# A change to a kernel

A Trainium2 kernel in raw Bass. Each change is traced through the code before it is run; then its result is given, and at the end why.

## The inputs

From the reference program:

~~~python
kernel_name = 'mk_perceiver_d2_seqx_r4_5b85a5'
~~~

The reference program's inputs, by name, type and shape:

~~~text
x: float32 [64, 64, 256]
ctx_1024: float32 [64, 256, 256]
mask_BxS2_ik0: int32 [64, 256]
L0_xattn_Wq: float32 [256, 256]
L0_xattn_bq: float32 [256]
L0_xattn_Wk: float32 [256, 256]
L0_xattn_bk: float32 [256]
L0_xattn_Wv: float32 [256, 256]
L0_xattn_bv: float32 [256]
L0_xattn_Wo: float32 [256, 256]
L0_xattn_bo: float32 [256]
L0_attn_context: float32 [2, 512, 192]
L0_attn_Wq: float32 [256, 1024]
L0_attn_Wk: float32 [192, 1024]
L0_attn_Wv: float32 [192, 1024]
L0_attn_Wout: float32 [1024, 256]
L0_attn_bout: float32 [256]
L0_ffn_ew: float32 [6, 3]
L0_ffn_act_w: float32 [6]
L0_ffn_We: float32 [20, 256, 256]
L0_ffn_be: float32 [20, 256]
L0_ffn_Wq: float32 [6, 256, 256]
L0_ffn_Wk: float32 [6, 256, 256]
L0_ffn_Wv: float32 [6, 256, 256]
L0_ffn_Wo: float32 [6, 256, 256]
L0_ffn_ln_g: float32 [256]
L0_ffn_ln_b: float32 [256]
L1_attn_A: float32 [16]
L1_attn_W_b: float32 [16, 256]
L1_attn_b_b: float32 [16]
L1_attn_W_c: float32 [256, 16]
L1_attn_b_c: float32 [256]
L1_attn_D: float32 [256]
L1_attn_W_t: float32 [1, 256]
L1_attn_b_t: float32 [1]
L1_attn_W_o: float32 [256, 256]
L1_attn_b_o: float32 [256]
L1_ffn_W_fc: float32 [1024, 256]
L1_ffn_b_fc: float32 [1024]
L1_ffn_A_fc: float32 [16, 256]
L1_ffn_B_fc: float32 [1024, 16]
L1_ffn_W_proj: float32 [256, 1024]
L1_ffn_b_proj: float32 [256]
L1_ffn_A_proj: float32 [16, 1024]
L1_ffn_B_proj: float32 [256, 16]
~~~

## The kernel

This version passes the check below. Parts that the changes do not touch are left out, as marked.

~~~python
from contextlib import ExitStack
import concourse.bass as bass
from concourse import mybir
F32 = mybir.dt.float32
I32 = mybir.dt.int32
ALU = mybir.AluOpType
ACT = mybir.ActivationFunctionType
AX = mybir.AxisListType
RMAX = bass.bass_isa.ReduceOp.max
P = 128
B, S, D = 64, 64, 256
TOK = B * S
CTX = 256
DH = D // P
BLK = 512
SUB = BLK // P
NBLK = TOK // BLK
LN_EPS = 1e-5
CELL_EPS = 1e-6
def rows(start, size):
    return bass.ds(start, size)
class Memory:
# ... lines 23 to 25 left out
    def sb(self, name, shape, dt=F32):
        return self.ctx.enter_context(self.nc.sbuf_tensor(f"{self.stage}_{name}", shape, dt))
    def ps(self, name, shape):
        return self.ctx.enter_context(self.nc.psum_tensor(f"{self.stage}_{name}", shape, F32))
    def sem(self, name):
        self.sems.append(self.nc.alloc_semaphore(f"{self.stage}_{name}"))
        return self.sems[-1]
# ... lines 33 to 52 left out
    def __init__(self, mem, const, bank_pair, name="", eps="eps"):
        self.ident, self.mhalf, self.eps = const["ident"], const["mhalf"], const[eps]
# ... lines 55 to 66 left out
        self.turned = mem.sem(name + "turned")
        self.turn_copied = mem.sem(name + "turn_copied")
# ... lines 69 to 113 left out
class FfnWeights:
# ... lines 115 to 117 left out
    HI, LO = 0, 1
    NAMES = ("fc", "proj")
    def __init__(self, mem, const, W_fc, b_fc, A_fc, B_fc, W_proj, b_proj, A_proj, B_proj):
        F32R = mybir.dt.float32r
        self.ident = const["ident"]
        self.sources = (W_fc, b_fc, A_fc, B_fc, W_proj, b_proj, A_proj, B_proj)
        F, R = W_fc.shape[0], A_fc.shape[0]
        FT = F // P
# ... lines 126 to 132 left out
        self.wT = {"fc": mem.sb("wT_fc", [P, DH, F]), "proj": mem.sb("wT_proj", [P, FT, D])}
        self.fc_bias_rows = mem.sb("fc_bias_rows", [FT, P])
        self.fc_bias = mem.sb("fc_bias", [P, FT])
        self.out_bias = mem.sb("out_bias", [P, D])
# ... lines 137 to 139 left out
        self.scale = mem.sb("scale", [P, 2])
        self.inv_scale = mem.sb("inv_scale", [P, 2])
        self.w_split = {"fc": mem.sb("ws_fc", [P, 2, DH, F], F32R), "proj": mem.sb("ws_proj", [P, 2, FT, D], F32R)}
        self.w_loaded = {name: mem.sem(f"w_loaded_{name}") for name in self.NAMES}
# ... lines 144 to 166 left out
        FT, wq, wT = self.FT, self.wq, self.wT
# ... lines 168 to 178 left out
        wT, lora_a, lora_bT, w_split = self.wT, self.lora_a, self.lora_bT, self.w_split
# ... lines 180 to 219 left out
        src, q = self.flat(self.w[self.NAMES[m]]), self.flat(self.wq[self.NAMES[m]])
# ... lines 221 to 232 left out
        src, q = self.flat(self.w[self.NAMES[m]]), self.flat(self.wq[self.NAMES[m]])
# ... lines 234 to 287 left out
def stage_masked_attention(nc, mem, const, x_in, ctx_in, mask_in, W_q, b_q, W_k, b_k, W_v, b_v, W_o, b_o, x_out):
    HEADS, DIM = 16, 16
    HALF_HEADS = P // DIM
    PAIRS = HEADS // 2
    KT = CTX // P
    UNITS = TOK // P
    STEPS = PAIRS
    PER_BATCH = STEPS // 2
    ROW, ROWS = 4, 2 * DIM
    GROUPS = 2 * DH
    SCALE = DIM ** -0.5
    SHUT = 1e20 * SCALE
# ... lines 300 to 309 stand in the diff
    bias_rows = mem.sb("bias_rows", [3 * DH, P])
    bias = mem.sb("bias", [P, 3, DH])
    out_bias = mem.sb("out_bias", [P, D])
    head_mask = mem.sb("head_mask", [P, HALF_HEADS])
    x_ln = mem.sb("x_ln", [P, 2, D])
    x_res = mem.sb("x_res", [P, 2, D])
    ctx_sb = mem.sb("ctx", [P, 2, 2, KT, D])
    mask_sb = mem.sb("mask", [P, 2, 2 * CTX], I32)
# ... lines 318 to 325 left out
    xn = mem.sb("xn", [P, D])
    xnT = mem.sb("xnT", [P, DH, P])
    w_kv = mem.sb("w_kv", [P, 2, 2, DH, D], F32R)
    ctxT = mem.sb("ctxT", [P, 2, DH, 2 * CTX], F32R)
# ... lines 330 to 342 stand in the diff
    w_copied = mem.sem("w_copied")
    w_hi = mem.sem("w_hi")
    w_lo = mem.sem("w_lo")
    pool_set = mem.sem("pool_set")
    x_loaded = [mem.sem(f"x_loaded{i}") for i in range(2)]
    res_loaded = [mem.sem(f"res_loaded{i}") for i in range(2)]
    ctx_loaded = [mem.sem(f"ctx_loaded{i}") for i in range(2)]
# ... lines 350 to 359 left out
    q_copied = mem.sem("q_copied")
    q_hi = mem.sem("q_hi")
    q_spread = mem.sem("q_spread")
    k_hi = mem.sem("k_hi")
# ... lines 364 to 378 stand in the diff
    y_mm = mem.sem("y_mm")
    bias_added = mem.sem("bias_added")
    y_ready = mem.sem("y_ready")
    y_stored = [mem.sem(f"y_stored{i}") for i in range(2)]
    block = mem.block()
    W_LOADS = 8
    Q, K, V, O = range(4)
    VALUE, SUM = 0, 1
    def units(eng, body):
        body(0, 0, True, False)
        body(1, 1, False, False)
        with eng.Fori(1, UNITS // 2 - 1) as i:
            for k in range(2):
                body(i * 2 + k, k, False, False)
        body(UNITS - 2, 0, False, False)
        body(UNITS - 1, 1, False, True)
    def later(u):
        return not isinstance(u, int) or u >= 2
    def positive(u):
        return not isinstance(u, int) or u >= 1
    def has_second(u):
# ... lines 400 to 405 stand in the diff
            sp.dma_start(w_raw[:, n], w.rearrange("(t p) i -> p t i", p=P)).then_inc(w_loaded, 16)
# ... lines 407 to 432 stand in the diff
        pool.wait_ge(pool_set, 1)
        pool.affine_select(out=head_mask[:, :], in_=head_mask[:, :], compare_op=ALU.is_ge, fill=0.0, base=0,
                           pattern=[[-DIM, HALF_HEADS]], channel_multiplier=1).then_inc(pool_set, 1)
# ... lines 436 to 442 stand in the diff
            pool.wait_ge(eps_added, u + 1)
            pool.tensor_tensor(rstd[:, :], var_eps[:, :], mhalf[:, 0:1], ALU.pow).then_inc(rstd_ready, 1)
        def normalise(u, k):
            if positive(u):
                pool.wait_ge(in_turned, u * 3 - 2)
            pool.wait_ge(rstd_ready, u + 1)
            pool.tensor_tensor(pool_cell[:, k:k + 1], mhalf[:, 0:1], mhalf[:, 0:1], ALU.add)
            pool.tensor_scalar(xn[:, :], x_ln[:, k, :], mean_var[:, 0:1], rstd[:, :], ALU.subtract, ALU.mult).then_inc(xn_ready, 1)
        def read_mask(u, k):
# ... lines 452 to 455 left out
            for b in range(2):
                ins = pool.tensor_scalar(shut[:, k, b].rearrange("p t r -> p r t"),
                                         mask_sb[:, k, b * CTX:(b + 1) * CTX].rearrange("p (r t) -> p r t", t=KT), 0.0, SHUT,
                                         ALU.is_equal, ALU.mult)
            ins.then_inc(shut_ready, 1)
        def spread(u, k):
            for part, there in ((HI, q_hi), (LO, q_copied)):
                pool.wait_ge(there, u + 1)
# ... lines 464 to 490 stand in the diff
        pool.wait_ge(prep_step, 1)
        spread(0, 0)
# ... lines 493 to 501 stand in the diff
        for n in range(4):
            for ih in range(DH):
# ... lines 504 to 510 stand in the diff
            if positive(v_):
                pe.wait_ge(v_copied, v_ * 2 - 1)
            for h in range(DH):
                mm = pe.transpose(ring[1][:, h * P:(h + 1) * P], xn[:, h * P:(h + 1) * P], ident[:, :])
            mm.then_inc(in_turned, 1)
        def turn_ctx(v_, k, h):
# ... lines 517 to 525 left out
        def project_q(v_):
            pe.wait_ge(in_copied, v_ * 3 + 3)
            for oh in range(DH):
                for ih in range(DH):
                    mm = pe.matmul(ring[1][:, oh * P:(oh + 1) * P], wT[:, Q, ih, oh * P:(oh + 1) * P], xnT[:, ih, :],
                                   start=(ih == 0), stop=(ih == DH - 1))
            mm.then_inc(q_ready, 1)
        def project_k(v_, oh):
            if oh == 1:
                pe.wait_ge(q_copied, v_ + 1)
            for i, (a, b) in enumerate(PASSES):
                for ih in range(DH):
                    mm = pe.matmul(ring[oh][:, :], w_kv[:, 0, a, ih, oh * P:(oh + 1) * P], ctxT[:, b, ih, :],
                                   start=(i == 0 and ih == 0), stop=(i == 2 and ih == DH - 1))
            mm.then_inc(k_ready, 1)
        def project_v(v_, b, behind_output):
            pe.wait_ge(k_copied, v_ * 2 + 2)
            if behind_output is not None:
                pe.wait_ge(y_ready, behind_output)
            dst = ring[1 - b]
            for t in range(KT):
                for i, (part_c, part_w) in enumerate(PASSES):
                    for ih in range(DH):
                        mm = pe.matmul(dst[:, t * D:(t + 1) * D], ctxT[:, part_c, ih, (b * KT + t) * P:(b * KT + t + 1) * P],
# ... lines 550 to 556 stand in the diff
        def scores(u, k, b):
            if b == 0:
                pe.wait_ge(q_spread, u * 2 + 2)
                pe.wait_ge(k_copied, u * 2 + 2)
            if b == 1 or positive(u):
                pe.wait_ge(min_found, u * STEPS + b * PER_BATCH)
            for hf in range(DH):
                for j, (part_q, part_k) in enumerate(PASSES):
                    for r in range(ROW):
                        here = slice(r * ROWS, (r + 1) * ROWS)
                        mm = pe.matmul(score[r][:, hf * CTX:(hf + 1) * CTX],
# ... lines 568 to 646 stand in the diff
        turn_x(1, 1)
        units(pe, body)
        attend(UNITS - 1, 1, GROUPS - 1)
        pe.wait_ge(y_ready, UNITS - 1)
        project_o(UNITS - 1)
    @block.scalar
    def _(act):
        act.wait_ge(w_turned, 1)
        act.activation(wT[:, Q].rearrange("p h o -> p (h o)"), score[Q][:, :], ACT.Copy, scale=-SCALE).then_inc(w_copied, 1)
        for n in range(1, 4):
# ... lines 657 to 664 stand in the diff
            act.wait_ge(in_turned, v_ * 3 + 1)
            act.activation(xnT[:, :, :].rearrange("p h t -> p (h t)"), ring[1][:, 0:D], ACT.Copy).then_inc(in_copied, 1)
        def copy_ctx(v_, h):
            act.wait_ge(in_turned, v_ * 3 + 2 + h)
            act.activation(ctxT[:, HI, h, :], ring[h][:, :], ACT.Copy).then_inc(ctx_hi, 1)
        def copy_q(v_):
            act.wait_ge(q_ready, v_ + 1)
            if positive(v_):
                act.wait_ge(q_spread, v_ * 2)
            for oh in range(DH):
                ins = act.activation(qT[:, HI, oh].rearrange("p b q -> p (b q)"), ring[1][:, oh * P:(oh + 1) * P], ACT.Identity, bias=bias[:, Q, oh:oh + 1])
            ins.then_inc(q_hi, 1)
        def copy_k(v_, k, oh):
            act.wait_ge(k_ready, v_ * 2 + oh + 1)
# ... lines 679 to 685 stand in the diff
            for i in range(2):
# ... lines 687 to 744 stand in the diff
            act.wait_ge(y_stored[k], 16 * (UNITS // 2))
    @block.vector
    def _(dve):
        def ln_stats(u, k):
            dve.wait_ge(x_loaded[k], loads(u, k))
            dve.bn_stats(stats[:, :], x_ln[:, k, :]).then_inc(stats_ready, 1)
            dve.wait_ge(stats_ready, u + 1)
            if positive(u):
                dve.wait_ge(xn_ready, u)
            dve.memset(cell[:, :], 0.0)
            dve.bn_aggr(mean_var[:, :], stats[:, :]).then_inc(var_ready, 1)
        def find_min(u, k, t):
            g = u * STEPS + t
            b, s = t // PER_BATCH, t % PER_BATCH
            if s == 0:
# ... lines 760 to 766 stand in the diff
                p = s * 2 + i
                ins = dve.tensor_tensor_reduce(prob[:, b, p, :], score[p % ROW][:, p // ROW * CTX:(p // ROW + 1) * CTX],
# ... lines 769 to 779 stand in the diff
            return dve.scalar_tensor_tensor(dst, src, b, hi.bitcast(F32), ALU.add, ALU.subtract)
        def q_lo(v_):
            dve.wait_ge(q_hi, v_ + 1)
            for oh in range(DH):
                lo, hi = (qT[:, part, oh].rearrange("p b q -> p (b q)") for part in (LO, HI))
                ins = low_biased(lo, ring[1][:, oh * P:(oh + 1) * P], bias[:, Q, oh:oh + 1], hi)
            ins.then_inc(q_copied, 1)
        def k_lo(v_, k, oh):
            dve.wait_ge(k_hi, v_ * DH + oh + 1)
            low_biased(kT[:, k, LO, oh, :], ring[oh][:, :], bias[:, K, oh:oh + 1], kT[:, k, HI, oh, :]).then_inc(k_copied, 1)
# ... lines 790 to 847 stand in the diff
        for h in range(DH):
            ctx_lo(0, h)
# ... lines 850 to 865 stand in the diff
    KEYS = context.shape[0] * context.shape[1]
    HEADS, DIM = W_q.shape[1] // P, P
    KB = KEYS // P
    CP, CT = CD // 2, 2
    SHARP = 1.5 * DIM ** -0.5
    HALF = BLK // 2
    UNITS = HEADS * NBLK
    POOL_BIASES = NBLK - SUB
    FIRST_QUERY, FIRST_SCORES = 2, (4, 5)
    W_LOADS = 4 * 16
    KV = 4
    HI, LO = 0, 1
    PASSES = ((HI, HI), (HI, LO), (LO, HI))
    F32R = mybir.dt.float32r
    F16 = mybir.dt.float16
    LIFT = 15 * 0.6931471805599453
    V_TOP = 2.0 ** 14
    ident = const["ident"]
# ... lines 884 to 893 left out
    out_bias = mem.sb("out_bias", [P, D])
# ... lines 895 to 903 left out
    inv_sum = mem.sb("inv_sum", [P, 2, SUB])
    prob = mem.sb("prob", [P, 2, KEYS])
    parts = mem.sb("parts", [P, 2, 2, KEYS], F16)
    probT = mem.sb("probT", [P, 2, 2, 2, 2, KB, P], F16)
    top = mem.sb("top", [P, 2])
    all_top = mem.sb("all_top", [2, 1])
    top_row = parts[0:2, 0, 0, 0:2 * P].bitcast(F32)
    bound = mem.sb("bound", [P, 1])
    v_down = mem.sb("v_down", [P, 1])
    v_up = mem.sb("v_up", [P, 1])
    oT = mem.sb("oT", [P, 2, 2, HALF], F32R)
# ... lines 915 to 925 left out
    w_loaded = [mem.sem(f"w_loaded{i}") for i in range(2)]
# ... lines 927 to 949 left out
    exp_done = mem.sem("exp_done")
    inv_ready = mem.sem("inv_ready")
    part_hi = mem.sem("part_hi")
    part_lo = mem.sem("part_lo")
    turned = [[mem.sem(f"turned{part}{s}") for s in range(SUB)] for part in range(2)]
    w_v_loaded = mem.sem("w_v_loaded")
    top_set = mem.sem("top_set")
    top_found = mem.sem("top_found")
    top_turned = mem.sem("top_turned")
    top_spread = mem.sem("top_spread")
    top_shared = mem.sem("top_shared")
    v_scaled = mem.sem("v_scaled")
# ... lines 962 to 966 left out
    y_stored = mem.sem("y_stored")
# ... lines 968 to 1014 left out
        def turn_probs(u, u_par, s):
            hf = s // 2
            for part, made in ((HI, part_hi), (LO, part_lo)):
                sp.wait_ge(made, u * SUB + s + 1)
                if u >= 1:
                    sp.wait_ge(turned[part][s], u * 16)
                    sp.wait_ge(pv_ready, u * 2 - 1 + hf)
                sp.dma_start_transpose(out=probT[:, u_par, hf, s % 2, part], in_=parts[:, s % 2, part, :]).then_inc(turned[part][s], 16)
# ... lines 1023 to 1052 left out
        def add_bias(n):
            pool.wait_ge(xn_ready, n + 1)
            x = x_all[:, n * SUB:(n + 1) * SUB, :]
            pool.tensor_tensor(x, x, out_bias[:, :].unsqueeze(1).to_broadcast([P, SUB, D]), ALU.add).then_inc(bias_added, 1)
# ... lines 1057 to 1061 left out
        def take_rest(u, s):
            pool.wait_ge(part_hi, u * SUB + s + 1)
            if s >= 2:
                pool.wait_ge(turned[LO][s - 2], u * 16 + 16)
            elif not isinstance(u, int) or u >= 1:
                pool.wait_ge(turned[LO][s + 2], u * 16)
            pool.tensor_tensor(parts[:, s % 2, LO, :], prob[:, s % 2, :], parts[:, s % 2, HI, :], ALU.subtract).then_inc(part_lo, 1)
# ... lines 1069 to 1092 left out
        def scores(g, par, u_par, s):
            for half in range(KEYS // 512):
                for i, (a, b) in enumerate(PASSES):
                    mm = pe.matmul(score[:, s % 2, half * 512:(half + 1) * 512], qT[:, u_par, a, s * P:(s + 1) * P],
                                   kT[:, par, b, half * 512:(half + 1) * 512], start=(i == 0), stop=(i == 2))
            mm.then_inc(score_ready, 1)
# ... lines 1099 to 1188 left out
        for hf, part in ((0, 1), (1, 0), (1, 1)):
            attend(UNITS - 1, 1, hf, 1, part)
        for hf in range(2):
# ... lines 1192 to 1210 left out
        def exp(u, u_par, s):
            g = u * SUB + s
            act.wait_ge(max_ready, g + 1)
            if not isinstance(g, int) or g >= 2:
                act.wait_ge(part_lo, g - 1)
            act.activation(prob[:, s % 2, :], score[:, s % 2, :], ACT.Exp, bias=neg_max[:, s % 2:s % 2 + 1], scale=SHARP,
                           accum_out=row_sum[:, u_par, s:s + 1]).then_inc(exp_done, 1)
# ... lines 1218 to 1282 left out
        for hf in range(2):
# ... lines 1284 to 1367 left out
        def find_top(m, of):
            dve.tensor_reduce(top[0:of.shape[0], m:m + 1], of, AX.XY, ALU.max, apply_absolute_value=True).then_inc(top_found, 1)
        def spread_top():
            dve.wait_ge(top_turned, 1)
            dve.tensor_reduce(all_top[:, :], misc_ps[0:2, 0:P], AX.X, ALU.max).then_inc(top_spread, 1)
            dve.wait_ge(top_spread, 1)
            dve.tensor_scalar(top_row[:, :], all_top[:, :].to_broadcast([2, P]), 1.0, None, ALU.mult).then_inc(top_spread, 1)
# ... lines 1375 to 1409 left out
        for hf in range(2):
            output_lo(UNITS * 2 - 2 + hf, hf)
            add_output(UNITS * 2 - 2 + hf, hf, NBLK - 1, 1)
def stage_cell(nc, mem, const, x_in, ew, act_w, W_e, b_e, W_q, W_k, W_v, W_o, ln_g, ln_b, x_out):
    NODES, PREV, HEADS = W_q.shape[0], 5, 8
    DIM = D // HEADS
    EDGES = W_e.shape[0]
    ROW = HEADS // DH
    GROUPS = SUB * DH
    SCALE = DIM ** -0.5
    ITER = NBLK // 2
    ident = const["ident"]
# ... lines 1422 to 1431 left out
    HI, LO = 0, 1
    PASSES = ((HI, HI), (HI, LO), (LO, HI))
# ... lines 1434 to 1437 left out
    ring = [mem.ps(f"ring{i}", [P, 512]) for i in range(2)]
# ... lines 1439 to 1457 left out
    x_res = mem.sb("x_res", [P, 2, SUB, D])
# ... lines 1459 to 1461 left out
    prob = mem.sb("prob", [P, 2, ROW, BLK])
    row_max = mem.sb("row_max", [P, ROW, GROUPS])
    row_sum = mem.sb("row_sum", [P, ROW, GROUPS])
    inv_sum = mem.sb("inv_sum", [P, ROW, GROUPS])
    probT = mem.sb("probT", [P, ROW, BLK])
    oT = mem.sb("oT", [P, 2, DH, BLK], F32R)
# ... lines 1468 to 1470 left out
    w_loaded = mem.sem("w_loaded")
# ... lines 1472 to 1495 left out
    res_loaded = [mem.sem(f"res_loaded{i}") for i in range(2)]
# ... lines 1497 to 1501 left out
    exp_done = mem.sem("exp_done")
    summed = mem.sem("summed")
    inv_ready = mem.sem("inv_ready")
# ... lines 1505 to 1508 left out
    y_stored = [mem.sem(f"y_stored{i}") for i in range(2)]
    block = mem.block()
    RAW_EDGE, RAW_W = 0, 3
    W_LOADS = 3
# ... lines 1513 to 1517 left out
        buf, at = (raw_places[0], m) if c % 2 == 0 else (raw_places[1 + m // 4], m % 4)
# ... lines 1519 to 1598 left out
        for X in range(2):
# ... lines 1600 to 1644 left out
        def turn_input(blk, X, banks=score):
# ... lines 1646 to 1659 left out
        def project_k(c, X, halves=range(DH)):
            k_src = node[:, X, :, place(source[c][1])]
            for oh in halves:
                project_rows(score[oh], 1, oh, k_src).then_inc(proj_ready, 1)
        def project_q(use, n, c, X):
            q_src = node[:, X, :, place(source[c][0])]
            for oh in range(DH):
                project_rows(ring_bank(use + oh, n + oh), 0, oh, q_src).then_inc(ring_ready, 1)
# ... lines 1668 to 1837 left out
        def copy_input(proj, X, banks=score):
# ... lines 1839 to 1858 left out
        def exp(a, r, X):
            act.wait_ge(subtracted, a * ROW + r + 1)
            act.activation(prob[:, X, r, :], prob[:, X, r, :], ACT.Exp, scale=SCALE).then_inc(exp_done, 1)
# ... lines 1862 to 1945 left out
        for X in range(2):
# ... lines 1947 to 1955 left out
        def low(dst, src, hi, bias=None):
# ... lines 1957 to 1994 left out
        def input_rest(blk, X, banks=score):
# ... lines 1996 to 2016 left out
        def add_bias(i, X):
            dve.wait_ge(res_loaded[X], (i + 1) * 16)
            dve.tensor_tensor(x_res[:, X], x_res[:, X], b_row[:, :].unsqueeze(1).to_broadcast([P, SUB, D]), ALU.add).then_inc(res_ready, 1)
# ... lines 2020 to 2037 left out
        for part in range(2):
# ... lines 2039 to 2083 left out
    UNITS = TOK // PAIR
    NBUF = 8
    KT = CTX // P
    ident, mhalf = const["ident"], const["mhalf"]
    x_sb = mem.sb("x", [P, NBUF, D])
    ctx_sb = mem.sb("ctx", [P, NBUF, 2, KT, D])
# ... lines 2090 to 2099 left out
    prob = mem.sb("prob", [P, 2, CTX])
    row_sum = mem.sb("row_sum", [P, 2])
    inv_sum = mem.sb("inv_sum", [P, 2])
    probT = mem.sb("probT", [P, 2, KT, P])
    y_sb = mem.sb("y", [P, 2, D])
    turn = [mem.ps(f"turn{i}", [P, 512]) for i in range(4)]
# ... lines 2106 to 2109 left out
    ctx_loaded = [mem.sem(f"ctx_loaded{i}") for i in range(NBUF)]
# ... lines 2111 to 2115 left out
    turned = mem.sem("turned")
    turn_copied = mem.sem("turn_copied")
# ... lines 2118 to 2121 left out
    exp_done = mem.sem("exp_done")
# ... lines 2123 to 2125 left out
    inv_ready = mem.sem("inv_ready")
    y_ready = mem.sem("y_ready")
    y_stored = [mem.sem(f"y_stored{i}") for i in range(2)]
# ... lines 2129 to 2142 left out
        def load(u, k):
            if not isinstance(u, int) or u >= NBUF:
                sp.wait_ge(y_ready, u - NBUF + 1)
            sp.dma_start(x_sb[:, k, :], x_in[rows(u * PAIR, PAIR), :]).then_inc(x_loaded[k], 16)
            sp.dma_start(ctx_sb[:, k].rearrange("p b t d -> p b (t d)"),
                         ctx_in[rows(u * 2, 2)].rearrange("b (p t) d -> p b (t d)", t=KT)).then_inc(ctx_loaded[k], 16)
# ... lines 2149 to 2262 left out
        def ln_stats(u, k):
            dve.wait_ge(x_loaded[k], 16 * ((u - k) // NBUF + 1) if isinstance(u, int) else (u - k) * (16 // NBUF) + 16)
            dve.bn_stats(stats[:, k % 2, :], x_sb[:, k, :]).then_inc(stats_ready, 1)
            dve.wait_ge(stats_ready, u + 1)
            dve.memset(cell[:, :], 0.0)
            dve.bn_aggr(mean_var[:, k, :], stats[:, k % 2, :]).then_inc(var_ready, 1)
        def copy_turned(u, k):
            dve.wait_ge(turned, u * 3 + 3)
            dve.tensor_copy(ctxT[:, k % 2, 1, :], turn[(k * 3 + 2) % 4][:, :]).then_inc(rest_copied, 1)
# ... lines 2272 to 2316 left out
    ident = const["ident"]
# ... lines 2318 to 2342 left out
    w_loaded = mem.sem("w_loaded")
# ... lines 2344 to 2563 left out
    HI, LO = 0, 1
    PASSES = ((HI, HI), (HI, LO), (LO, HI))
# ... lines 2566 to 2580 left out
    y_stored = mem.sem("y_stored")
# ... lines 2582 to 2586 left out
        def add_bias(n):
            pool.wait_ge(norm.xn_ready, n + 1)
            pool.tensor_tensor(of_block(n), of_block(n), ffn.out_bias[:, :].unsqueeze(1).to_broadcast([P, SUB, D]), ALU.add).then_inc(bias_added, 1)
# ... lines 2590 to 2700 left out
        mem = Memory(nc, outer, "const")
        const = {"ident": mem.sb("ident", [P, P])} | {n: mem.sb(n, [P, 8]) for n in ("mhalf", "eps", "eps_cell")}
# ... lines 2703 to 2721 left out
    for name, value in inputs.items():
# ... lines 2723 to 2728 left out
~~~

## The check

Each version is built for the chip and then run in the instruction-level simulator with its race detector on. The run must end, and the outputs must be finite and agree with the reference within bounds. A version can fail by a data race, a semaphore race, a deadlock, NaN or inf, wrong values, a read of memory that it has not written, or a refusal by the build. The simulator fills memory that was never written with NaN and refuses most reads of bytes that still belong to an earlier tile. The race detector takes semaphore waits and drains, with what follows from them, as order. Queue order serves between TensorE's matmuls and transposes, except in the row-tile case below; on another engine it does not order a compute instruction's write after an earlier compute instruction's read, whatever the distance. It also counts as data races, when nothing orders them, two engines on one PSUM bank and 32-partition quadrant, reads included; two matmuls from different row tiles of one tiling mode into one bank and quadrant; and two Pool instructions in which different Q7 cores both read or both write the same 16 partitions, the cores being counted from each operand's start partition. A wait on an engine's compute instruction covers its earlier compute instructions. Most reads of SBUF or PSUM bytes last written under another tensor's name are refused, padding included.

## Change 1, to the kernel above

~~~diff
--- before.py
+++ after.py
@@ -300,10 +300,11 @@
     HI, LO = 0, 1
     PASSES = ((HI, HI), (HI, LO), (LO, HI))
     F32R = mybir.dt.float32r
+    F16 = mybir.dt.float16
+    V_TOP = 2.0 ** 14
     ident, mhalf = const["ident"], const["mhalf"]
     score = [mem.ps(f"score{i}", [P, 512]) for i in range(ROW)]
-    turn = mem.ps("turn", [P, 512])
-    heads = mem.ps("heads", [P, 512])
+    heads = [mem.ps(f"heads{b}", [P, 512]) for b in range(2)]
     ring = [mem.ps(f"ring{i}", [P, 512]) for i in range(2)]
     w_raw = mem.sb("w_raw", [P, 4, DH, D])
     wT = mem.sb("wT", [P, 4, DH, D])
@@ -330,13 +331,21 @@
     qT = mem.sb("qT", [P, 2, DH, 2, S], F32R)
     q_diag = mem.sb("q_diag", [P, 2, 2, DH, 2, 2, S], F32R)
     kT = mem.sb("kT", [P, 2, 2, DH, 2 * CTX], F32R)
-    v = mem.sb("v", [P, 2, 2 * KT, D])
+    v = mem.sb("v", [P, 2, 2, 2, 2 * KT, D], F16)
     prob = mem.sb("prob", [P, 2, PAIRS, CTX])
     row_min = mem.sb("row_min", [P, 2, PAIRS])
-    ones = mem.sb("ones", [P, ROWS])
-    probT = mem.sb("probT", [P, PER_BATCH, 2, KT, P])
+    ones = mem.sb("ones", [P, 2, ROWS], F16)
+    parts = mem.sb("parts", [P, GROUPS, 2, ROW * CTX], F16)
+    probT = mem.sb("probT", [P, GROUPS, 2, ROW * KT, P], F16)
     parity = mem.sb("parity", [P, 2])
-    o_sb = mem.sb("o", [P, 2, DH, 2, S])
+    top = mem.sb("top", [P, 2, 2])
+    w_top = mem.sb("w_top", [P, 2])
+    top_max = mem.sb("top_max", [2, 1])
+    top_row = mem.sb("top_row", [2, P])
+    w_bound = mem.sb("w_bound", [P, 2])
+    v_up = mem.sb("v_up", [P, 2, 2])
+    v_down = mem.sb("v_down", [P, 2, 2])
+    inv_sum = mem.sb("inv_sum", [P, 2, DH, S])
     oT = mem.sb("oT", [P, DH, P])
     w_loaded = mem.sem("w_loaded")
     w_turned = mem.sem("w_turned")
@@ -364,15 +373,23 @@
     k_ready = mem.sem("k_ready")
     k_copied = mem.sem("k_copied")
     v_ready = mem.sem("v_ready")
+    v_hi = mem.sem("v_hi")
     v_copied = mem.sem("v_copied")
+    v_cleared = mem.sem("v_cleared")
+    w_bounded = mem.sem("w_bounded")
+    top_found = mem.sem("top_found")
+    top_turned = mem.sem("top_turned")
+    top_spread = mem.sem("top_spread")
+    top_shared = mem.sem("top_shared")
+    v_scaled = mem.sem("v_scaled")
+    part_hi = mem.sem("part_hi")
+    part_lo = mem.sem("part_lo")
+    turned = [[mem.sem(f"turned{part}{j}") for j in range(GROUPS)] for part in range(2)]
     shut_ready = mem.sem("shut_ready")
     score_ready = mem.sem("score_ready")
     min_found = mem.sem("min_found")
     exp_done = mem.sem("exp_done")
-    turn_ready = mem.sem("turn_ready")
-    turn_copied = mem.sem("turn_copied")
     heads_ready = mem.sem("heads_ready")
-    o_picked = mem.sem("o_picked")
     inv_ready = mem.sem("inv_ready")
     o_scaled = mem.sem("o_scaled")
     prep_step = mem.sem("prep_step")
@@ -400,6 +417,9 @@
         return not isinstance(u, int) or u + 2 < UNITS
     def loads(u, k):
         return (u - k) * 8 + 16
+    def own_heads(t, o, tiles=None):
+        flat = t if tiles is None else t.rearrange("p (t d) -> p t d", t=tiles)
+        return flat.rearrange("p t (h o i) -> p t h o i", o=2, i=DIM)[:, :, :, o, :]
     @block.sync
     def _(sp):
         for n, w in enumerate((W_q, W_k, W_v, W_o)):
@@ -407,26 +427,48 @@
         for n, b in enumerate((b_q, b_k, b_v)):
             sp.dma_start(bias_rows[n * DH:(n + 1) * DH, :], b.rearrange("(t p) -> t p", p=P)).then_inc(w_loaded, 16)
         sp.dma_start(out_bias[:, :], b_o.partition_broadcast(P)).then_inc(w_loaded, 16)
-        def load(u, k, first, last):
-            if later(u):
+        def load(u):
+            k = u % 2
+            if u >= 2:
                 sp.wait_ge(xn_ready, u - 1)
             sp.dma_start(x_ln[:, k, :], x_in[rows(u * P, P), :]).then_inc(x_loaded[k], 16)
-            if later(u):
+            if u >= 2:
                 sp.wait_ge(in_turned, (u - 1) * 3)
+                sp.wait_ge(top_found, u)
             sp.dma_start(ctx_sb[:, k].rearrange("p b t d -> p b (t d)"),
                          ctx_in[rows(u * 2, 2)].rearrange("b (p t) d -> p b (t d)", t=KT)).then_inc(ctx_loaded[k], 16)
-            if later(u):
+            if u >= 2:
                 sp.wait_ge(shut_ready, u - 1)
             sp.dma_start(mask_sb[:, k, :], mask_in[rows(u * 2, 2)].rearrange("b c -> (b c)").partition_broadcast(P))\
                 .then_inc(mask_loaded[k], 16)
-            if not first:
-                load_res(u - 1, 1 - k, isinstance(u, int) and u <= 2)
-        def load_res(u, k, first):
-            if not first:
-                sp.wait_ge(y_stored[k], loads(u, k) - 16)
-            sp.dma_start(x_res[:, k, :], x_in[rows(u * P, P), :]).then_inc(res_loaded[k], 16)
-        units(sp, load)
-        load_res(UNITS - 1, 1, False)
+        def load_res(u):
+            if u >= 2:
+                sp.wait_ge(y_stored[u % 2], u // 2 * 16)
+            sp.dma_start(x_res[:, u % 2, :], x_in[rows(u * P, P), :]).then_inc(res_loaded[u % 2], 16)
+        def turn_probs(u, j, part):
+            sp.wait_ge(part_hi if part == HI else part_lo, u * GROUPS + j + 1)
+            if u >= 1:
+                sp.wait_ge(heads_ready, (u - 1) * GROUPS + j + 1)
+            sp.dma_start_transpose(out=probT[:, j, part], in_=parts[:, j, part, :]).then_inc(turned[part][j], 16)
+        for u in range(3):
+            load(u)
+        load_res(0)
+        for part in (HI, LO):
+            turn_probs(0, 0, part)
+        turn_probs(0, 1, HI)
+        for u in range(UNITS):
+            turn_probs(u, 1, LO)
+            turn_probs(u, 2, HI)
+            turn_probs(u, 2, LO)
+            if u + 3 < UNITS:
+                load(u + 3)
+            turn_probs(u, 3, HI)
+            turn_probs(u, 3, LO)
+            if u + 1 < UNITS:
+                turn_probs(u + 1, 0, HI)
+                turn_probs(u + 1, 0, LO)
+                load_res(u + 1)
+                turn_probs(u + 1, 1, HI)
     @block.gpsimd
     def _(pool):
         pool.memset(head_mask[:, :], 1.0).then_inc(pool_set, 1)
@@ -436,7 +478,10 @@
         pool.wait_ge(pool_set, 2)
         pool.affine_select(out=head_mask[:, :], in_=head_mask[:, :], compare_op=ALU.is_ge, fill=0.0, base=DIM - 1,
                            pattern=[[DIM, HALF_HEADS]], channel_multiplier=-1).then_inc(pool_set, 1)
-        pool.memset(ones[:, :], 1.0).then_inc(pool_set, 1)
+        pool.memset(ones[:, :, :], 0.0).then_inc(pool_set, 1)
+        pool.wait_ge(pool_set, 4)
+        for o in range(2):
+            pool.memset(ones[:, o, o * DIM:(o + 1) * DIM], 1.0).then_inc(pool_set, 1)
         def inverse_std(u):
             pool.wait_ge(var_ready, u + 1)
             pool.tensor_tensor(var_eps[:, :], mean_var[:, 1:2], const["eps"][:, 0:1], ALU.add).then_inc(eps_added, 1)
@@ -464,27 +509,31 @@
                 pool.tensor_tensor(q_diag[:, k, part].rearrange("p h b o q -> p (h b) o q"),
                                    qT[:, part].bitcast(F32).rearrange("p h b q -> p (h b) q").unsqueeze(2).to_broadcast([P, 2 * DH, 2, S]),
                                    parity[:, :].unsqueeze(1).unsqueeze(3).to_broadcast([P, 2 * DH, 2, S]), ALU.mult).then_inc(q_spread, 1)
-        def scale_o(u):
-            pool.wait_ge(inv_ready, u + 1)
+        def take_rest(u, j):
+            b, hf = j // DH, j % DH
+            pool.wait_ge(part_hi, u * GROUPS + j + 1)
             if positive(u):
-                pool.wait_ge(y_mm, u + 1)
-            pool.tensor_tensor(oT[:, :, :], o_sb[:, VALUE].rearrange("p h b q -> p h (b q)"),
-                               o_sb[:, SUM].rearrange("p h b q -> p h (b q)"), ALU.mult).then_inc(o_scaled, 1)
+                pool.wait_ge(turned[LO][j], u * 16)
+            pool.tensor_tensor(parts[:, j, LO, :], prob[:, b, hf * ROW:(hf + 1) * ROW, :].rearrange("p r c -> p (r c)"),
+                               parts[:, j, HI, :], ALU.subtract).then_inc(part_lo, 1)
         def add_bias(u, k):
             pool.wait_ge(res_loaded[k], loads(u, k))
             pool.tensor_tensor(x_res[:, k, :], x_res[:, k, :], out_bias[:, :], ALU.add).then_inc(bias_added, 1)
         def body(u, k, first, last):
+            take_rest(u, 1)
             if not last:
                 read_mask(u + 1, 1 - k)
-            if not first:
-                scale_o(u - 1)
+            take_rest(u, 2)
             if not last:
                 spread(u + 1, 1 - k)
+            take_rest(u, 3)
+            add_bias(u, k)
+            if not last:
                 if has_second(u):
                     inverse_std(u + 2)
                     normalise(u + 2, k)
-            add_bias(u, k)
-        pool.wait_ge(pool_set, 4)
+                take_rest(u + 1, 0)
+        pool.wait_ge(pool_set, 6)
         inverse_std(0)
         normalise(0, 0)
         read_mask(0, 0)
@@ -493,9 +542,9 @@
         pool.wait_ge(w_loaded, 16 * W_LOADS)
         inverse_std(1)
         normalise(1, 1)
-        pool.wait_ge(prep_step, 3)
+        pool.wait_ge(prep_step, 4)
+        take_rest(0, 0)
         units(pool, body)
-        scale_o(UNITS - 1)
     @block.tensor
     def _(pe):
         pe.wait_ge(w_loaded, 16 * W_LOADS)
@@ -504,7 +553,7 @@
                 for t in range(DH):
                     mm = pe.transpose(score[n][:, ih * D + t * P:ih * D + (t + 1) * P], w_raw[:, n, t, ih * P:(ih + 1) * P], ident[:, :])
             mm.then_inc(w_turned, 1)
-        pe.transpose(heads[:, 0:3 * DH], bias_rows[:, :], ident[0:3 * DH, 0:3 * DH]).then_inc(w_turned, 1)
+        pe.transpose(heads[0][:, 0:3 * DH], bias_rows[:, :], ident[0:3 * DH, 0:3 * DH]).then_inc(w_turned, 1)
         pe.wait_ge(w_copied, 6)
         def turn_x(v_, k):
             pe.wait_ge(xn_ready, v_ + 1)
@@ -550,7 +599,7 @@
                                        w_kv[:, 1, part_w, ih, :], start=(i == 0 and ih == 0), stop=(i == 2 and ih == DH - 1))
             mm.then_inc(v_ready, 1)
         def project_o(u):
-            pe.wait_ge(o_scaled, u + 1)
+            pe.wait_ge(o_scaled, u * 2 + 2)
             for ih in range(DH):
                 mm = pe.matmul(ring[0][:, 0:D], oT[:, ih, :], wT[:, O, ih, :], start=(ih == 0), stop=(ih == DH - 1))
             mm.then_inc(y_mm, 1)
@@ -568,79 +617,83 @@
                                        q_diag[here, k, part_q, hf, b].rearrange("p o q -> p (o q)"),
                                        kT[here, k, part_k, hf, b * CTX:(b + 1) * CTX], start=(j == 0), stop=(j == 2))
             mm.then_inc(score_ready, 1)
-        def turn_probs(u, t):
-            g = u * STEPS + t
-            b, s = t // PER_BATCH, t % PER_BATCH
-            pe.wait_ge(exp_done, g + 1)
-            if t > 0 or positive(u):
-                pe.wait_ge(turn_copied, g)
-            for i in range(2):
-                for kt in range(KT):
-                    mm = pe.transpose(turn[:, (i * KT + kt) * P:(i * KT + kt + 1) * P], prob[:, b, s * 2 + i, kt * P:(kt + 1) * P], ident[:, :])
-            mm.then_inc(turn_ready, 1)
+        def turn_top(v_, k):
+            pe.transpose(heads[1][0:2, D:D + P], top[:, k, :], ident[:, :]).then_inc(top_turned, 1)
+        def share_top():
+            pe.transpose(heads[1][:, D + P:D + P + 2], top_row[:, :], ident[0:2, 0:2]).then_inc(top_shared, 1)
         def attend(u, k, j):
             b, hf = j // DH, j % DH
-            pe.wait_ge(turn_copied, u * STEPS + 2 * j + 2)
+            for part in (HI, LO):
+                pe.wait_ge(turned[part][j], u * 16 + 16)
             if j == 0:
                 pe.wait_ge(v_copied, u * 2 + 2)
             if hf == 0 and (b == 1 or positive(u)):
-                pe.wait_ge(o_picked, u * 4 + b * 2)
-            for what in (VALUE, SUM):
-                at = (what * DH + hf) * P
-                for kt in range(KT):
+                pe.wait_ge(o_scaled, u * 2 + b - 1)
+            value = [(v[:, k, part_v, o, b * KT + kt, :], part_p, kt, o) for kt in range(KT) for part_v, part_p in PASSES for o in range(2)]
+            total = [(None, part_p, kt, o) for kt in range(KT) for part_p in (HI, LO) for o in range(2)]
+            for what, terms in ((VALUE, value), (SUM, total)):
+                at = (what * DH + hf) * S
+                for n, (lhs, part_p, kt, o) in enumerate(terms):
                     for r in range(ROW):
                         p = hf * ROW + r
-                        lhs = v[:, k, b * KT + kt, p * ROWS:(p + 1) * ROWS] if what == VALUE else ones[:, :]
-                        mm = pe.matmul(heads[r * ROWS:(r + 1) * ROWS, at:at + P], lhs,
-                                       probT[:, p // 2, p % 2, kt, :], start=(kt == 0), stop=(kt == KT - 1))
+                        mm = pe.matmul(heads[b][r * ROWS:(r + 1) * ROWS, at:at + S],
+                                       ones[:, o, :] if lhs is None else lhs[:, p * ROWS:(p + 1) * ROWS],
+                                       probT[:, j, part_p, r * KT + kt, o * S:(o + 1) * S], start=(n == 0), stop=(n == len(terms) - 1))
             mm.then_inc(heads_ready, 1)
         def body(u, k, first, last):
             nxt = None if last else u + 1
-            turn_probs(u, 0)
             if not first:
                 attend(u - 1, 1 - k, GROUPS - 1)
             if not last:
-                turn_ctx(nxt, 1 - k, 0)
-            turn_probs(u, 1)
+                for h in range(DH):
+                    turn_ctx(nxt, 1 - k, h)
+            scores(u, k, 1)
             if not last:
-                turn_ctx(nxt, 1 - k, 1)
-            scores(u, k, 1)
-            turn_probs(u, 2)
+                if not first:
+                    pe.wait_ge(o_scaled, u * 2)
+                pe.wait_ge(top_found, nxt + 1)
+                project_q(nxt)
+                turn_top(nxt, 1 - k)
+                project_k(nxt, 0)
             attend(u, k, 0)
-            turn_probs(u, 3)
             if not last:
-                project_q(nxt)
-                project_k(nxt, 0)
-            turn_probs(u, 4)
-            attend(u, k, 1)
-            if not last:
+                pe.wait_ge(top_spread, nxt * 2 + 4)
                 project_k(nxt, 1)
-            turn_probs(u, 5)
+                share_top()
             if not first:
                 if not last:
                     pe.wait_ge(k_copied, nxt * 2 + 1)
                 project_o(u - 1)
-            turn_probs(u, 6)
-            attend(u, k, 2)
+            attend(u, k, 1)
             if not last:
                 scores(nxt, 1 - k, 0)
                 project_v(nxt, 0, None)
-            turn_probs(u, 7)
+                pe.wait_ge(v_scaled, u * 2 + 4)
+            attend(u, k, 2)
             if not last:
                 project_v(nxt, 1, None if first else u)
                 if has_second(u):
                     turn_x(u + 2, k)
+        pe.wait_ge(w_bounded, 1)
+        pe.transpose(heads[1][0:2, D:D + P], w_top[:, :], ident[:, :]).then_inc(top_turned, 1)
+        pe.wait_ge(top_spread, 2)
+        pe.transpose(heads[1][:, D + P:D + P + 2], top_row[:, :], ident[0:2, 0:2]).then_inc(top_shared, 1)
         turn_x(0, 0)
         turn_ctx(0, 0, 0)
         turn_ctx(0, 0, 1)
         project_q(0)
-        pe.wait_ge(prep_step, 2)
+        pe.wait_ge(prep_step, 3)
         for ih in range(DH):
-            mm = pe.matmul(heads[:, 0:D], oT[:, ih, :], wT[:, O, ih, :], start=(ih == 0), stop=(ih == DH - 1))
+            mm = pe.matmul(heads[0][:, 0:D], oT[:, ih, :], wT[:, O, ih, :], start=(ih == 0), stop=(ih == DH - 1))
         mm.then_inc(y_mm, 1)
+        pe.wait_ge(w_bounded, 2)
+        pe.wait_ge(top_found, 1)
+        turn_top(0, 0)
         pe.wait_ge(w_lo, 1)
         project_k(0, 0)
         project_k(0, 1)
+        pe.wait_ge(top_spread, 4)
+        share_top()
         scores(0, 0, 0)
         project_v(0, 0, None)
         project_v(0, 1, None)
@@ -657,8 +710,8 @@
             act.wait_ge(w_turned, n + 1)
             act.activation(wT[:, n].rearrange("p h o -> p (h o)"), score[n][:, :], ACT.Copy).then_inc(w_copied, 1)
         act.wait_ge(w_turned, 5)
-        act.activation(bias[:, Q, :], heads[:, 0:DH], ACT.Copy, scale=-SCALE).then_inc(w_copied, 1)
-        act.activation(bias[:, K:V + 1, :].rearrange("p n h -> p (n h)"), heads[:, DH:3 * DH], ACT.Copy).then_inc(w_copied, 1)
+        act.activation(bias[:, Q, :], heads[0][:, 0:DH], ACT.Copy, scale=-SCALE).then_inc(w_copied, 1)
+        act.activation(bias[:, K:V + 1, :].rearrange("p n h -> p (n h)"), heads[0][:, DH:3 * DH], ACT.Copy).then_inc(w_copied, 1)
         act.wait_ge(w_copied, 6)
         act.activation(w_kv[:, :, HI].rearrange("p n h o -> p n (h o)"), wT[:, K:V + 1].rearrange("p n h o -> p n (h o)"), ACT.Copy).then_inc(w_hi, 1)
         def copy_x(v_):
@@ -679,7 +732,11 @@
             act.activation(kT[:, k, HI, oh, :], ring[oh][:, :], ACT.Identity, bias=bias[:, K, oh:oh + 1]).then_inc(k_hi, 1)
         def copy_v(v_, k, b):
             act.wait_ge(v_ready, v_ * 2 + b + 1)
-            act.activation(v[:, k, b * KT:(b + 1) * KT, :].rearrange("p t d -> p (t d)"), ring[1 - b][:, :], ACT.Copy).then_inc(v_copied, 1)
+            act.wait_ge(v_scaled, v_ * 2 + 2)
+            for o in range(2):
+                ins = act.activation(own_heads(v[:, k, HI, o, b * KT:(b + 1) * KT, :], o), own_heads(ring[1 - b][:, :], o, KT), ACT.Copy,
+                                     scale=v_down[:, k, b:b + 1])
+            ins.then_inc(v_hi, 1)
         def exp(u, t):
             b, s = t // PER_BATCH, t % PER_BATCH
             act.wait_ge(min_found, u * STEPS + t + 1)
@@ -687,58 +744,60 @@
                 p = s * 2 + i
                 ins = act.activation(prob[:, b, p, :], prob[:, b, p, :], ACT.Exp, bias=row_min[:, b, p:p + 1], scale=-1.0)
             ins.then_inc(exp_done, 1)
-        def copy_turned(u, t):
-            act.wait_ge(turn_ready, u * STEPS + t + 1)
-            if t >= PER_BATCH or positive(u):
-                act.wait_ge(heads_ready, u * GROUPS + t // 2 - 1)
-            act.activation(probT[:, t % PER_BATCH].rearrange("p i k q -> p (i k q)"), turn[:, :], ACT.Copy).then_inc(turn_copied, 1)
+        def take_leading(u, j):
+            b, hf = j // DH, j % DH
+            act.wait_ge(exp_done, u * STEPS + 2 * j + 2)
+            if positive(u):
+                act.wait_ge(turned[HI][j], u * 16)
+            act.activation(parts[:, j, HI, :], prob[:, b, hf * ROW:(hf + 1) * ROW, :].rearrange("p r c -> p (r c)"), ACT.Copy).then_inc(part_hi, 1)
         def store(u, k):
             act.wait_ge(y_ready, u + 1)
             act.dma_start(x_out[rows(u * P, P), :], x_res[:, k, :]).then_inc(y_stored[k], 16)
         def body(u, k, first, last):
-            exp(u, 3)
             if not last:
-                copy_ctx(u + 1, 0)
-            copy_turned(u, 1)
-            if not last:
-                copy_ctx(u + 1, 1)
-            copy_turned(u, 2)
+                for h in range(DH):
+                    copy_ctx(u + 1, h)
             exp(u, 4)
-            copy_turned(u, 3)
             exp(u, 5)
             if not last:
                 copy_q(u + 1)
+            take_leading(u, 2)
+            if not last:
                 copy_k(u + 1, 1 - k, 0)
             exp(u, 6)
+            exp(u, 7)
             if not last:
                 copy_k(u + 1, 1 - k, 1)
-            copy_turned(u, 5)
-            exp(u, 7)
-            copy_turned(u, 6)
-            if not last:
-                exp(u + 1, 0)
-                copy_v(u + 1, 1 - k, 0)
-            copy_turned(u, 7)
+            take_leading(u, 3)
             if not first:
                 store(u - 1, 1 - k)
             if not last:
+                exp(u + 1, 0)
                 exp(u + 1, 1)
+                copy_v(u + 1, 1 - k, 0)
+                take_leading(u + 1, 0)
+                exp(u + 1, 2)
+                exp(u + 1, 3)
                 copy_v(u + 1, 1 - k, 1)
+                take_leading(u + 1, 1)
                 if has_second(u):
                     copy_x(u + 2)
-                exp(u + 1, 2)
         copy_x(0)
         copy_ctx(0, 0)
         copy_ctx(0, 1)
         copy_q(0)
         copy_k(0, 0, 0)
         copy_k(0, 0, 1)
+        act.wait_ge(v_cleared, 1)
         exp(0, 0)
         copy_v(0, 0, 0)
         exp(0, 1)
+        take_leading(0, 0)
         copy_v(0, 0, 1)
+        exp(0, 2)
+        exp(0, 3)
+        take_leading(0, 1)
         copy_x(1)
-        exp(0, 2)
         units(act, body)
         store(UNITS - 1, 1)
         for k in range(2):
@@ -760,7 +819,7 @@
                 if b == 0:
                     dve.wait_ge(shut_ready, u + 1)
                 if positive(u):
-                    dve.wait_ge(turn_ready, (u - 1) * STEPS + (b + 1) * PER_BATCH)
+                    dve.wait_ge(part_lo, (u - 1) * GROUPS + (b + 1) * DH)
                 dve.wait_ge(score_ready, u * 2 + b + 1)
                 dve.memset(score_cell[:, :], 0.0)
             for i in range(2):
@@ -769,11 +828,6 @@
                                                shut[:, k, b].rearrange("p t r -> p (t r)"), 1.0, 3.4e38, ALU.add, ALU.min,
                                                row_min[:, b, p:p + 1])
             ins.then_inc(min_found, 1)
-        def copy_turned(u, t):
-            dve.wait_ge(turn_ready, u * STEPS + t + 1)
-            if t >= PER_BATCH or positive(u):
-                dve.wait_ge(heads_ready, u * GROUPS + t // 2 - 1)
-            dve.tensor_copy(probT[:, t % PER_BATCH].rearrange("p i k q -> p (i k q)"), turn[:, :]).then_inc(turn_copied, 1)
         def low(dst, src, hi):
             return dve.tensor_tensor(dst, src, hi.bitcast(F32), ALU.subtract)
         def low_biased(dst, src, b, hi):
@@ -790,58 +844,78 @@
         def ctx_lo(v_, h):
             dve.wait_ge(ctx_hi, v_ * DH + h + 1)
             low(ctxT[:, LO, h, :], ring[h][:, :], ctxT[:, HI, h, :]).then_inc(in_copied, 1)
-        def pick(u, b):
+        def v_lo(v_, k, b):
+            dve.wait_ge(v_hi, v_ * 2 + b + 1)
+            for o in range(2):
+                hi, lo = (own_heads(v[:, k, part, o, b * KT:(b + 1) * KT, :], o) for part in (HI, LO))
+                ins = dve.scalar_tensor_tensor(lo, own_heads(ring[1 - b][:, :], o, KT), v_down[:, k, b:b + 1], hi, ALU.mult, ALU.subtract)
+            ins.then_inc(v_copied, 1)
+        def find_top(v_, k):
+            dve.wait_ge(ctx_loaded[k], loads(v_, k))
+            if later(v_):
+                dve.wait_ge(top_turned, v_)
+            dve.tensor_reduce(top[:, k, :], ctx_sb[:, k].rearrange("p b t d -> p b (t d)"), AX.X, ALU.max, apply_absolute_value=True)\
+                .then_inc(top_found, 1)
+        def spread_top(n):
+            dve.wait_ge(top_turned, n + 1)
+            dve.tensor_reduce(top_max[:, :], heads[1][0:2, D:D + P], AX.X, ALU.max).then_inc(top_spread, 1)
+            dve.wait_ge(top_spread, n * 2 + 1)
+            dve.tensor_scalar(top_row[:, :], top_max[:, :].to_broadcast([2, P]), 1.0, None, ALU.mult).then_inc(top_spread, 1)
+        def scale_top(v_, k):
+            dve.wait_ge(top_shared, v_ + 2)
+            dve.tensor_scalar(v_up[:, k, :], heads[1][:, D + P:D + P + 2], w_bound[:, 0:1], 1e-30, ALU.mult, ALU.max).then_inc(v_scaled, 1)
+            dve.wait_ge(v_scaled, v_ * 2 + 1)
+            dve.reciprocal(v_down[:, k, :], v_up[:, k, :]).then_inc(v_scaled, 1)
+        def scale_o(u, k, b):
             dve.wait_ge(heads_ready, u * GROUPS + (b + 1) * DH)
             if b == 0 and positive(u):
-                dve.wait_ge(o_scaled, u)
-            src = heads[:, :].rearrange("p (w h o q) -> p w h o q", w=2, o=2, q=S)
-            for what in (VALUE, SUM):
-                ins = dve.tensor_scalar(o_sb[:, what, :, b, :], src[:, what, :, 0, :], parity[:, 0:1], None, ALU.mult)
-            ins.then_inc(o_picked, 1)
-            dve.wait_ge(o_picked, u * 4 + b * 2 + 1)
-            for what in (VALUE, SUM):
-                ins = dve.scalar_tensor_tensor(o_sb[:, what, :, b, :], src[:, what, :, 1, :], parity[:, 1:2], o_sb[:, what, :, b, :],
-                                               ALU.mult, ALU.add)
-            ins.then_inc(o_picked, 1)
-        def invert(u):
-            dve.wait_ge(o_picked, (u + 1) * 4)
-            sums = o_sb[:, SUM].rearrange("p h b q -> p (h b q)")
-            dve.reciprocal(sums, sums).then_inc(inv_ready, 1)
+                dve.wait_ge(y_mm, u + 1)
+            value, total = (heads[b][:, what * DH * S:(what + 1) * DH * S].rearrange("p (h q) -> p h q", h=DH) for what in (VALUE, SUM))
+            dve.reciprocal(inv_sum[:, b], total).then_inc(inv_ready, 1)
+            dve.wait_ge(inv_ready, u * 2 + b + 1)
+            dve.scalar_tensor_tensor(oT[:, :, b * S:(b + 1) * S], value, v_up[:, k, b:b + 1], inv_sum[:, b], ALU.mult, ALU.mult).then_inc(o_scaled, 1)
         def finish(u, k):
             dve.wait_ge(bias_added, u + 1)
             dve.wait_ge(y_mm, u + 2)
             dve.tensor_tensor(x_res[:, k, :], ring[0][:, 0:D], x_res[:, k, :], ALU.add).then_inc(y_ready, 1)
         def body(u, k, first, last):
-            copy_turned(u, 0)
-            find_min(u, k, 3)
             if not first:
-                pick(u - 1, 1)
-                invert(u - 1)
+                scale_o(u - 1, 1 - k, 1)
             if not last:
                 for h in range(DH):
                     ctx_lo(u + 1, h)
-            find_min(u, k, 4)
-            find_min(u, k, 5)
+            for t in range(PER_BATCH, STEPS):
+                find_min(u, k, t)
             if not last:
+                spread_top(u + 2)
                 q_lo(u + 1)
-            find_min(u, k, 6)
-            copy_turned(u, 4)
-            if not last:
+                if has_second(u):
+                    ln_stats(u + 2, k)
                 k_lo(u + 1, 1 - k, 0)
-            pick(u, 0)
-            find_min(u, k, 7)
-            if not last:
+                scale_top(u + 1, 1 - k)
                 k_lo(u + 1, 1 - k, 1)
-            if not last and has_second(u):
-                ln_stats(u + 2, k)
+                if has_second(u):
+                    find_top(u + 2, k)
             if not first:
                 finish(u - 1, 1 - k)
+            scale_o(u, k, 0)
             if not last:
-                for t in range(3):
+                for t in range(PER_BATCH):
                     find_min(u + 1, 1 - k, t)
+                for b in range(2):
+                    v_lo(u + 1, 1 - k, b)
+        dve.memset(v[:, :, :, :, :, :].rearrange("p k a o t d -> p (k a o t d)"), 0.0).then_inc(v_cleared, 1)
         dve.wait_ge(pool_set, 3)
         dve.tensor_reduce(parity[:, :], head_mask[:, :].rearrange("p (r o) -> p o r", o=2), AX.X, ALU.add).then_inc(prep_step, 1)
+        dve.wait_ge(w_loaded, 16 * W_LOADS)
+        dve.tensor_reduce(w_top[:, :], w_raw[:, V], AX.X, ALU.max, apply_absolute_value=True).then_inc(w_bounded, 1)
         ln_stats(0, 0)
+        spread_top(0)
+        find_top(0, 0)
+        dve.wait_ge(top_shared, 1)
+        dve.tensor_scalar(w_bound[:, 1:2], heads[1][:, D + P:D + P + 1], D / V_TOP, None, ALU.mult).then_inc(prep_step, 1)
+        dve.wait_ge(prep_step, 2)
+        dve.tensor_scalar(w_bound[:, 0:1], heads[1][:, D + P + 1:D + P + 2], D / V_TOP, w_bound[:, 1:2], ALU.mult, ALU.max).then_inc(w_bounded, 1)
         dve.wait_ge(w_hi, 1)
         merge = "p n h o -> p n (h o)"
         low(w_kv[:, :, LO].rearrange(merge), wT[:, K:V + 1].rearrange(merge), w_kv[:, :, HI].rearrange(merge)).then_inc(w_lo, 1)
@@ -850,16 +924,19 @@
         dve.tensor_copy(oT[:, :, :], bias[:, V, :].unsqueeze(2).to_broadcast([P, DH, P])).then_inc(prep_step, 1)
         q_lo(0)
         dve.wait_ge(y_mm, 1)
-        dve.tensor_tensor(out_bias[:, :], heads[:, 0:D], out_bias[:, :], ALU.add).then_inc(prep_step, 1)
+        dve.tensor_tensor(out_bias[:, :], heads[0][:, 0:D], out_bias[:, :], ALU.add).then_inc(prep_step, 1)
+        spread_top(1)
         for oh in range(DH):
             k_lo(0, 0, oh)
-        dve.wait_ge(w_loaded, 16 * W_LOADS)
+        scale_top(0, 0)
         ln_stats(1, 1)
-        for t in range(3):
+        find_top(1, 1)
+        for t in range(PER_BATCH):
             find_min(0, 0, t)
+        for b in range(2):
+            v_lo(0, 0, b)
         units(dve, body)
-        pick(UNITS - 1, 1)
-        invert(UNITS - 1)
+        scale_o(UNITS - 1, 1, 1)
         finish(UNITS - 1, 1)
 def stage_wide_attention(nc, mem, const, x_in, context, W_q, W_k, W_v, W_out, b_out, x_out):
     CD = context.shape[2]
~~~

### Trace

1. Hunks in order.
 - Tiles: `turn` and `heads` become `heads[0]`, `heads[1]`. `v` is F16 [P,2,2,2,4,256], `ones` is [P,2,32] F16, `parts` is new, `probT` is F16, and `top`, `w_top`, `top_max`, `top_row`, `w_bound`, `v_up`, `v_down`, `inv_sum` replace `o_sb`.
 - Semaphores: `v_hi`, `v_cleared`, `w_bounded`, `top_*`, `v_scaled`, `part_hi`, `part_lo` and eight `turned` come in; three go.
 - SP: unrolled loads and DMA transposes.
 - Pool: `ones` in two halves, and `take_rest` for `scale_o`.
 - PE: `turn_top`, `share_top`, a new `attend`, a new order.
 - ACT: scaled `copy_v`, and `take_leading`.
 - DVE: `v_lo`, `find_top`, `spread_top`, `scale_top`, `scale_o`, and longer setup.

2. Space. PSUM: 4 score + 2 heads + 2 ring = 8 banks, as before. SBUF growth: `v` 8192 to 16384 bytes, `parts` +16384, `probT` 8192 to 16384, small tiles about +1.7 KiB, `o_sb` -2 KiB. The large printed tiles come to roughly 150 KiB, far below the usable 208 KiB.

3. Transpose shape. `parts[:, j, part, :]` is [128,1024] and its target is [128,8,128], two-byte, SBUF, 128 partitions. Column r*256+kt*128+p lands in block r*KT+kt, which `attend` reads. All transposes issue from SP, so the two-stream corruption the Trainium skill's DMA page warns of cannot arise.

4. Meaning of `attend`. Score partitions are (o q), so a `probT` block has columns o*64+q. `v[..., o, ...]` is nonzero only in the heads of parity o, and `ones[:, o]` only in columns o*16 to o*16+15. Both o terms accumulate into the same 64 columns, giving row r*32+o*16+i its own head. The first term has `start`, and in each quadrant each group closes before the next opens. The four r values are column tiles, one quadrant each, with full K=128. VALUE fills columns 0–127 and SUM 128–255. No overlap with top columns 256–385.

5. Are the zeros of `v` there first? DVE clears all 8192 elements and increments `v_cleared`; ACT waits for it before `copy_v`, and `v_lo` waits `v_hi`. Closed. `ones` is zeroed (count 4), waited on, then set (counts 5, 6); Pool waits 6 before anything that leads to `part_lo`, which PE's `turned[LO]` rests on.

6. Setup counts. `prep_step`: parity 1, `w_bound[:, 1]` 2, `oT` 3, `out_bias` 4; the waits are 1, 2, 3, 4. `spread_top(n)` waits `top_turned` n+1: weights make 1, unit v makes v+2, and it is called with v+1. It leaves `top_spread` at 2n+2; PE waits 2, 4 and nxt*2+4, so for nxt=1 the value is 6, made by `spread_top(2)`. `top_shared` is 1 for weights, v+2 for a unit. `v_scaled` is 2v+2. All agree.

7. Bank `heads[1]`. DVE reads it for the weight bound; `turn_top(0,0)` waits `w_bounded` 2. `scale_top(0,0)` reads it; `turn_top(1,1)` waits `top_found` 2, from `find_top(1,1)`, issued later on DVE. In body u=5, `turn_top(6)` waits `o_scaled` 10, the end of `scale_o(4,1)`. `spread_top(7)` reads while PE works on ring[0] and `heads[0]`; `share_top` waits `top_spread` 16. After it PE touches ring, `heads[0]` and score until `v_scaled` 14, exactly `scale_top(6)`, then `attend(5,2)`. No PE/DVE meeting. The last body has no top work, and `attend(31,2)` waits `o_scaled` 62.

8. Bank `heads[0]`. `attend(u,0)` waits `o_scaled` 2u-1, the reader `scale_o(u-1,0)`. At u=0 the DVE read for `out_bias` is `prep_step` 4, which Pool awaits before `take_rest(0,0)`, hence before `turned[LO][0]`. Closed.

9. `prob` and `parts`. Can ACT overwrite `parts[..HI]` while Pool still reads it? `take_leading(u,j)` names only `exp_done` and `turned[HI]`. But its exp followed `find_min(u)`, which waits `part_lo` (u-1)*4+(b+1)*2, covering `take_rest(u-1,j)`. Closed by that line. The same wait covers `prob` and `row_min`. Pool's write of LO waits `turned[LO][j]` u*16. `probT` is rewritten after `heads_ready` (u-1)*4+j+1.

10. Same-engine overwrite on DVE, which queue order does not cover. `v_up[:, 1-k]` is read by `scale_o(u-1,..,1)` and written by `scale_top(u+1)` in the same body. PE waits `o_scaled` 2u before `turn_top`, and DVE waits `top_turned` from it in `spread_top(u+2)`. Closed. `inv_sum[:, b]`: `attend` waits the older `o_scaled`, and DVE waits `heads_ready`. `v_down`: `v_lo` to `v_copied` to `attend` to `heads_ready`. `top_max`: `top_spread` to PE to the next `top_turned`. `stats` at `ln_stats(u+2)`: `bn_aggr(u+1)` to Pool to `turn_x(u+1)` to `scores(u,1)`, whose `score_ready` DVE awaited in `find_min`. `oT` waits `y_mm` u+1, from `project_o(u-1)`.

11. `ring` with two readers. `v_copied` now comes from `v_lo`, which waited `v_hi`, so `turn_x`'s wait v_*2-1 covers ACT and DVE on ring[1]. ring[0] goes from `k_lo` (`k_copied` nxt*2+1) to `project_o` to `finish` (`y_ready` u) to `project_v(nxt,1)`. Waits inside `turn_ctx` are left out; the turn order x, h0, h1 is kept.

12. Deadlock, setup. SP's `load(2)` needs `top_found` 2, `in_turned` 3, `xn_ready` 1, `shut_ready` 1. `find_top(1,1)` follows `scale_top(0,0)`, needing `share_top`, `project_k`, `q_lo` and ACT copies; none needs a `turned`. PE's weight transpose waits `w_bounded` 1 and DVE reaches `spread_top(0)` after it; `find_top(0,0)` is before PE needs `top_found` 1. No cycle.

13. Deadlock, middle u=5. SP sits at `load(8)` until `top_found` 8, `find_top(7)` in DVE body 5. Before it DVE needs `share_top(6)`, behind `attend(5,0)`, whose `turned[..][0]` was issued in SP's body 4. `take_leading(5,3)` and `turn_probs(5,3)` come later, and nothing before `find_top(7)` needs them. `load_res(6)` waits `y_stored[0]` 48 (units 0, 2, 4); ACT's `store(4)` precedes `take_leading(6,0)`, so it is already issued. `scores(6,0)` waits `min_found` 48, from `find_min(5,7)`. `attend(5,1)` needs `turn_probs(5,1,LO)`, first in SP's body 5. Pool's `add_bias(5)` needs `load_res(5)` from SP's body 4. No cycle. At the end u+3, u+1 and `has_second` cut off the loads, and `scale_o(31,1,1)` and `finish` complete the tail.

14. DMA reuse. `load(u)` waits both `in_turned` (u-1)*3 and `top_found` u, so PE and DVE have left the `ctx_sb` slot. Each `turned` has one DMA in flight, since its source is rewritten only after the full count.

15. Numbers. |v| ≤ D·max|ctx|·max|W|, and `v_up` is that over 2^14, so F16 holds it; the max with 1e-30 avoids division by zero. `prob` ≤ 1 and each row sum is at least about 1, so an F16 remainder loses near 2^-25 absolute per term. Three passes for value and two for sum suffice. `v_up` restores the scale; b_v stays folded into `out_bias`.

16. Legality. `own_heads` views have three free dimensions. `low`-type operations read at most one PSUM tensor. Matmul operands are both F16. The ACT Copy takes `scale=v_down[...]`, a [P,1] operand, which the Trainium skill's ScalarE page allows. Pool touches no PSUM.

17. Weighing: no fault is found. The riskiest access is `share_top`/`scale_top` beside `attend` in `heads[1]`, closed by `pe.wait_ge(v_scaled, u * 2 + 4)`. What risk remains is in lines left out and in builder checks. The forecast is a pass.

Verdict before the run: it passes the check (chance of passing: 80 in 100).

### Result

The version passed the check. It also gave the right result on a Trainium2 chip.

## Why change 1 passed

A near version failed with a data race:

~~~text
RaceCondition: Single-core race (core 0)
WRITE(mask_inv_sum) without proper synchronization with prior op READ(mask_inv_sum) which is DVE instruction #1831, but this WRITE is only synchronized with DVE instructions through #1830.
[cut]
~~~

From that version to this one:

~~~diff
--- before.py
+++ after.py
@@ -346,5 +346,5 @@
     v_up = mem.sb("v_up", [P, 2, 2])
     v_down = mem.sb("v_down", [P, 2, 2])
-    inv_sum = mem.sb("inv_sum", [P, DH, S])
+    inv_sum = mem.sb("inv_sum", [P, 2, DH, S])
     oT = mem.sb("oT", [P, DH, P])
     w_loaded = mem.sem("w_loaded")
@@ -872,7 +872,7 @@
                 dve.wait_ge(y_mm, u + 1)
             value, total = (heads[b][:, what * DH * S:(what + 1) * DH * S].rearrange("p (h q) -> p h q", h=DH) for what in (VALUE, SUM))
-            dve.reciprocal(inv_sum[:, :, :], total).then_inc(inv_ready, 1)
+            dve.reciprocal(inv_sum[:, b], total).then_inc(inv_ready, 1)
             dve.wait_ge(inv_ready, u * 2 + b + 1)
-            dve.scalar_tensor_tensor(oT[:, :, b * S:(b + 1) * S], value, v_up[:, k, b:b + 1], inv_sum[:, :, :], ALU.mult, ALU.mult).then_inc(o_scaled, 1)
+            dve.scalar_tensor_tensor(oT[:, :, b * S:(b + 1) * S], value, v_up[:, k, b:b + 1], inv_sum[:, b], ALU.mult, ALU.mult).then_inc(o_scaled, 1)
         def finish(u, k):
             dve.wait_ge(bias_added, u + 1)
~~~

The easy place to break is the tail of `scale_o`, where `scale_o(31, 1, 0)` and `scale_o(31, 1, 1)` follow each other on DVE. The second waits `heads_ready` 128, from `attend(31, 1, 3)`. Before that, PE waits only `o_scaled` 62 in `attend(31, 1, 2)`, which covers `scale_o(30, 0, 1)` and not `o_scaled` 63. Nothing therefore orders the second reciprocal after the first `scalar_tensor_tensor` read.

`dve.reciprocal(inv_sum[:, b], total)` makes the two touch different bytes. The previous read of half 1, in unit 30, is covered because `scale_o(31, 1, 0)` waits `y_mm` 32, behind PE's wait `o_scaled` 62.

The near version had one shared `inv_sum`. Its message names an unordered WRITE after the READ by DVE #1831, with cover only through #1830, likely the reciprocal awaited through `inv_ready`. The pair is likely this tail: in earlier units `v_lo(u + 1, ...)` waits `v_hi`, which follows exps that waited `min_found` of later `find_min` calls, so the read is covered.

The deciding rule is the check's: off TensorE, queue order does not order a compute instruction's write after an earlier compute instruction's read.

The trace in hindsight. The forecast was right. Step 10 decided it: `inv_sum[:, b]` is closed through the older `o_scaled` and `heads_ready`. Recounted, `attend(u, k, 0)` waits 2u-1 and `attend(u, k, 2)` waits 2u, the previous reads of the same half. It did not say that the b index carries this, nor look at the tail pair. Step 11 rested partly on left-out lines of `turn_ctx`; step 2 on a rough total of printed tiles. The result settles both, and the builder checks doubted in step 17; the chip run gave the right result too.

To carry over. When a DVE scratch tile is written and read once per half-unit, check the write after the earlier read separately in the tail, where the waits of the next unit's work are gone; a wait for the write alone does not cover its reader.
